# A change to a kernel

A Trainium2 kernel in raw Bass. Each change is traced through the code before it is run; then its result is given, and at the end why.

## The inputs

From the reference program:

~~~python
kernel_name = 'mk_decoder_preln_d1_seqx_r4_4657a9'
~~~

The reference program's inputs, by name, type and shape:

~~~text
x: float32 [8, 256, 512]
ctx_2048: float32 [8, 256, 512]
L0_attn_in_proj_w: float32 [10272, 512]
L0_attn_conv_w: float32 [6144, 1, 4]
L0_attn_conv_b: float32 [6144]
L0_attn_dt_bias: float32 [32]
L0_attn_A_log: float32 [32]
L0_attn_D: float32 [32]
L0_attn_norm_w: float32 [4096]
L0_attn_out_proj_w: float32 [512, 4096]
L0_ffn_gate_up_proj: float32 [4, 512, 1024]
L0_ffn_down_proj: float32 [4, 512, 512]
~~~

## The kernel

This version passes the check below. Parts that the changes do not touch are left out, as marked.

~~~python
from contextlib import ExitStack
import concourse.bass as bass
from concourse import mybir
F32 = mybir.dt.float32
F32R = mybir.dt.float32r
BF16 = mybir.dt.bfloat16
ALU = mybir.AluOpType
ACT = mybir.ActivationFunctionType
AX_X = mybir.AxisListType.X
P = 128
E = 512
KT = E // P
NB, S = 8, 256
TOK = NB * S
# ... lines 15 to 19 left out
G = 8
HPG = H // G
INNER = H * P
# ... lines 23 to 25 left out
CTAPS = 4
CP = CTAPS + 1
XH = 8
XD = S // XH
# ... lines 30 to 34 left out
def after(eng, sem, value):
    if isinstance(value, int) and value <= 0:
        return
    eng.wait_ge(sem, value)
def placed(eng, value):
    return value if isinstance(value, int) else eng.snap(value)
# ... lines 41 to 76 left out
def prepare(nc, sh, half):
    n = f"p{half}_"
    RING = 4
    with ExitStack() as ctx:
        def sb(name, shape, dt):
            return ctx.enter_context(nc.sbuf_tensor(n + name, shape, dt))
# ... lines 83 to 93 left out
        hi_ok, lo_ok = sh.sem(n + "hi_ready"), sh.sem(n + "lo_ready")
        with nc.Block() as block:
# ... lines 96 to 102 left out
            def _(pool):
                for i in range(2):
                    t = slice(i * HT // 2, (i + 1) * HT // 2)
# ... lines 106 to 108 left out
            def _(act):
                for t in range(HT):
                    act.wait_ge(turn_ok, t + 1)
                    act.activation(sh.x_hi[:, :, t * P:(t + 1) * P],
                                   turned[t % RING][:, :].rearrange("p (k c) -> p k c", k=KT),
                                   ACT.Copy).then_inc(hi_ok, 1)
            @block.vector
            def _(dve):
                for i in range(2):
# ... lines 118 to 125 left out
                    t = slice(half_tiles[0], half_tiles[-1] + 1)
                    dve.tensor_scalar(vare[:, t], mv[:, t, 1], LN_EPS, None, ALU.add).then_inc(vare_ok, 1)
                def lo(t):
                    dve.wait_ge(hi_ok, t + 1)
                    dve.tensor_tensor(sh.x_lo[:, :, t * P:(t + 1) * P],
                                      turned[t % RING][:, :].rearrange("p (k c) -> p k c", k=KT),
                                      sh.x_hi[:, :, t * P:(t + 1) * P].bitcast(F32),
                                      ALU.subtract).then_inc(lo_ok, 1)
                for t in range(HT):
                    dve.wait_ge(rstd_ok, 2 * t // HT + 1)
                    after(dve, turn_ok, t - RING + 1)
                    dve.tensor_scalar(xn[:, t % RING, :], x[:, t, :], mv[:, t, 0:1], rstd[:, t:t + 1],
                                      ALU.subtract, ALU.mult).then_inc(xn_ok, 1)
# ... lines 139 to 151 left out
class Finish:
    def __init__(self, nc, sh, ctx, half):
        n = f"f{half}_"
        def sb(name, shape, dt):
            return ctx.enter_context(nc.sbuf_tensor(n + name, shape, dt))
        self.sh, self.rows = sh, slice(half * HALF, (half + 1) * HALF)
# ... lines 158 to 171 left out
    def store_queries(self, sp):
        for i in range(2):
            sp.wait_ge(self.xn_ok, HT // 2 * (i + 1))
            t = slice(HT // 2 * i, HT // 2 * (i + 1))
# ... lines 176 to 192 left out
    def normalise(self, dve):
        dve.wait_ge(self.rstd_ok, 1)
        for t in range(HT):
            dve.tensor_scalar(self.xn[:, t, :], self.sh.acc[:, t, :], self.mv[:, t, 0:1], self.rstd[:, t:t + 1],
                              ALU.subtract, ALU.mult).then_inc(self.xn_ok, 1)
def in_proj(pe, bank, w_hi, w_lo, sh, q):
    t = slice(q * CHUNK, (q + 1) * CHUNK)
    for i, (w, x) in enumerate(((w_hi, sh.x_hi), (w_hi, sh.x_lo), (w_lo, sh.x_hi))):
        for k in range(KT):
            mm = pe.matmul(bank[:, :], w[:, k, :], x[:, k, t], start=(i == 0 and k == 0),
# ... lines 203 to 206 left out
def state_inputs(nc, sh, half):
# ... lines 208 to 210 left out
    with ExitStack() as ctx:
        def sb(name, shape, dt):
            return ctx.enter_context(nc.sbuf_tensor(n + name, shape, dt))
        def ps(name):
            return ctx.enter_context(nc.psum_tensor(n + name, [P, 512], F32))
        raw = sb("raw", [P, 2, 2, KT, P], F32)
# ... lines 217 to 251 left out
        csp_ok, cs_ok = sh.sem(n + "cumsum_ready"), sh.sem(n + "cumsum_copied")
# ... lines 253 to 255 left out
        before = Finish(nc, sh, ctx, half - 1) if half else None
        winv = sh.d_winT.rearrange("(k p) c -> p k c", p=P)
        def col(g, i):
            return 2 * INNER + i * G * P + g * P
        def cpar(g, i):
            return H + i * G + g
        def chunk(c):
            return slice(c % NQ * CHUNK, (c % NQ + 1) * CHUNK)
        def tokens(ap):
            return ap.rearrange("p (t h) -> p t h", h=H)
        with nc.Block() as block:
            @block.sync
            def _(sp):
                def load(g, r):
                    for i in range(2):
                        at = placed(sp, col(g, i))
                        after(sp, w_lo_ok, 2 * (g - 2) + i + 1)
                        sp.dma_start(raw[:, r, i, :, :], winv[:, :, bass.ds(at, P)]).then_inc(w_ld[r][i], 16)
                def store(g):
                    at = placed(sp, g)
                    sp.wait_ge(out_ok, 4 * (g + 1))
                    sp.dma_start(sh.d_cbt[bass.ds(at, 1), :, :].rearrange("g p c -> (g p) c"),
                                 cbt[:, :, :].rearrange("p b c -> p (b c)")).then_inc(cbt_st, 16)
                sp.dma_start(wdt[:, :, :], winv[:, :, 2 * INNER + 2 * G * P:]).then_inc(par_ld, 16)
# ... lines 280 to 290 left out
                sp.dma_start(sh.acc[:, :, :], sh.d_x.rearrange("(n p) e -> p n e", p=P)[
                    :, half * HT:(half + 1) * HT, :]).then_inc(acc_ld, 16)
                store(0)
                with sp.Fori(2, G // 2) as pair:
                    for r in range(2):
                        load(2 * pair + r, r)
                        store(2 * pair + r - 3)
                sp.wait_ge(chain, NCHAIN)
                sp.wait_ge(rows_set, 3)
                sp.dma_start(sh.d_seg[:, :, :], rows[:, :, :]).then_inc(rows_st, 16)
                for g in range(G - 3, G):
                    store(g)
                sp.wait_ge(cbt_st, 16 * G)
                sp.wait_ge(rows_st, 16)
                sp.wait_ge(acc_ld, 16)
            @block.gpsimd
            def _(pool):
                def low(g, r):
                    for i in range(2):
                        pool.wait_ge(w_hi_ok, 2 * g + i + 1)
                        pool.tensor_tensor(w_lo[:, r, i, :, :], raw[:, r, i, :, :],
                                           w_hi[:, r, i, :, :].bitcast(F32), ALU.subtract).then_inc(w_lo_ok, 1)
                pool.memset(tri[:, :, :], 1.0).then_inc(tri_ok, 1)
                low(0, 0)
                if before:
                    before.invert(pool)
                pool.wait_ge(tri_ok, 1)
                pool.affine_select(out=tri[:, 0, :], in_=tri[:, 0, :], compare_op=ALU.is_ge, fill=0.0,
                                   base=0, pattern=[[1, P]], channel_multiplier=-1).then_inc(tri_ok, 1)
                pool.affine_select(out=tri[:, 1, :], in_=tri[:, 1, :], compare_op=ALU.is_gt, fill=0.0,
                                   base=0, pattern=[[-1, P]], channel_multiplier=1).then_inc(tri_ok, 1)
                pool.memset(rows[:, 0:3, SEG_L:], 1.0).then_inc(rows_set, 1)
# ... lines 323 to 333 stand in the diff
                    pool.tensor_copy(rows[:, 3 + r, SEG_X:SEG_W], src[:, HALF:]).then_inc(chain, 1)
                    c += 2
                    pool.wait_ge(chain, c)
                    pool.tensor_tensor(rows[:, 3 + r, SEG_L:SEG_L + HALF], zero[:, :].broadcast_to([H, HALF]),
                                       rows[:, r, SEG_R:SEG_R + HALF], ALU.subtract).then_inc(chain, 1)
                    c += 1
                    if r < 2:
                        pool.tensor_tensor(dst[:, 0:HALF], src[:, 0:HALF], rows[:, r, SEG_R:SEG_R + HALF],
                                           ALU.subtract).then_inc(chain, 1)
                        pool.tensor_tensor(dst[:, HALF:], src[:, HALF:], rows[:, 3 + r, SEG_X:SEG_W],
                                           ALU.subtract).then_inc(chain, 1)
# ... lines 345 to 352 stand in the diff
            def _(pe):
                def products(g, r):
                    pe.wait_ge(bc_ok, NC * (g + 1))
                    for b in range(4):
                        t = b * S
                        pe.matmul(prod[b][:, 0:S], bc[:, r, 0, t:t + P], bc[:, r, 1, t:t + S], start=True, stop=True)
                        pe.matmul(prod[b][:, S:TRI], bc[:, r, 0, t + P:t + S], bc[:, r, 1, t + P:t + S],
                                  start=True, stop=True).then_inc(prod_ok, 1)
                def body(g, r, first=False, beside=lambda c: None):
                    for c in range(NC):
                        i, q = c // NQ, c % NQ
                        if q == 0:
                            pe.wait_ge(w_lo_ok, 2 * g + i + 1)
                        if not first:
                            pe.wait_ge(conv_ok, 3 * (NC * (g - 1) + c + 1))
                        in_proj(pe, pin[c], w_hi[:, r, i, :, :], w_lo[:, r, i, :, :], sh, q).then_inc(in_ok, 1)
                        beside(c)
                        if c == 2 and not first:
                            products(g - 1, 1 - r)
                def steps():
                    pe.wait_ge(wdtl_ok, 1)
                    for q in range(NQ):
                        for i, (w, x) in enumerate(((wdt_hi, sh.x_hi), (wdt_hi, sh.x_lo), (wdt_lo, sh.x_hi))):
                            for k in range(KT):
                                mm = pe.matmul(b_z[q][0:H, :], w[:, k, :], x[:, k, chunk(q)],
                                               start=(i == 0 and k == 0), stop=(i == 2 and k == KT - 1))
                        mm.then_inc(zp_ok, 1)
                def beside_first(c):
                    if c == 1:
                        pe.wait_ge(dt_ok, 1)
                        for t in range(HT):
                            mm = pe.transpose(b_dt[:, t * H:(t + 1) * H], dt[:, t * P:(t + 1) * P],
# ... lines 385 to 398 left out
                def beside_second(c):
                    if c == 2:
                        pe.wait_ge(cs_ok, 3)
# ... lines 402 to 404 left out
                with pe.Fori(1, G // 2) as pair:
                    for r in range(2):
                        body(2 * pair + r, r)
                products(G - 1, 1)
            @block.scalar
            def _(act):
                def split(g, r, i, load):
# ... lines 412 to 414 left out
                    act.activation(w_hi[:, r, i, :, :], raw[:, r, i, :, :], ACT.Copy).then_inc(w_hi_ok, 1)
# ... lines 416 to 419 left out
                def copy(g, b):
                    act.wait_ge(prod_ok, 4 * g + b + 1)
                    after(act, cbt_st, 16 * g)
                    act.activation(cbt[:, b, :], prod[b][:, 0:TRI], ACT.Copy).then_inc(out_ok, 1)
                def body(g, r, load, first=False, last=False):
                    for c in range(NC):
# ... lines 426 to 431 left out
                        act.activation(cb[:, c, :], pin[c][:, :], ACT.Identity,
                                       bias=sh.convp[:, bass.ds(j, 1), CTAPS],
                                       scale=sh.convp[:, bass.ds(j, 1), CTAPS - 1]).then_inc(tap_ok, 1)
                        if c:
                            tanh(g, r, c - 1)
                        elif not first:
# ... lines 438 to 443 left out
                        if c == NC - 1 and first:
                            for b in range(3):
                                act.wait_ge(csp_ok, b + 1)
                                act.activation(cs[:, 512 * b:512 * (b + 1)], b_cs[b][0:H, :], ACT.Copy).then_inc(
                                    cs_ok, 1)
                act.wait_ge(par_ld, 48)
                act.activation(wdt_hi[:, :, :], wdt[:, :, :], ACT.Copy).then_inc(wdt_ok, 1)
# ... lines 451 to 456 left out
                act.activation(az[:, :], az[:, :], ACT.Exp, scale=-1.0).then_inc(sp_ok, 1)
# ... lines 458 to 461 left out
                with act.Fori(1, G // 2 - 1) as pair:
                    body(2 * pair, 0, pair + 1)
                    body(2 * pair + 1, 1, pair + 2)
                body(G - 2, 0, G // 2)
                body(G - 1, 1, None, last=True)
                tanh(G - 1, 1, NC - 1)
                for b in range(4):
                    copy(G - 1, b)
            @block.vector
            def _(dve):
# ... lines 472 to 476 left out
                def body(g, r, first=False):
                    for c in range(NC):
# ... lines 479 to 489 left out
                        elif not first:
# ... lines 491 to 500 left out
                dve.tensor_tensor(wdt_lo[:, :, :], wdt[:, :, :], wdt_hi[:, :, :].bitcast(F32),
                                  ALU.subtract).then_inc(wdtl_ok, 1)
# ... lines 503 to 514 left out
                with dve.Fori(1, G // 2) as pair:
                    for r in range(2):
                        body(2 * pair + r, r)
                gated(G - 1, 1, NC - 1)
def state_space(nc, sh, half):
    n = f"s{half}_"
    NS = NQ * HPG
    NT = CHUNK // P
    NSTR = 3 * HPG
    RING = 4
# ... lines 525 to 531 left out
    SWAP = G // 2
    with ExitStack() as ctx:
        def sb(name, shape, dt):
            return ctx.enter_context(nc.sbuf_tensor(n + name, shape, dt))
        def ps(name):
            return ctx.enter_context(nc.psum_tensor(n + name, [P, 512], F32))
        raw = sb("raw", [P, RING, 512], F32)
# ... lines 539 to 564 left out
        scaled, hi_ok, lo_ok = sem("o_scaled"), sem("whi_ready"), sem("wlo_ready")
# ... lines 566 to 587 left out
        def known(first, s, d):
            return not first or s >= d
# ... lines 590 to 595 left out
        with nc.Block() as block:
            @block.sync
            def _(sp):
                def load(kind, t, g):
                    i = nth(kind, t, g)
                    slot = slot_of(kind, t)
                    at = placed(sp, head(g, t // 2) * P + (INNER if t % 2 == 0 else 0) if kind == "w" else
                                (HPG * g + t) * P * E)
                    if slot % 2 == 0:
                        after(sp, lo_ok, i - RING + 2)
                    if kind == "w":
                        sp.dma_start(raw[:, slot, :].rearrange("p (k c) -> p k c", k=KT),
                                     winv[:, :, bass.ds(at, P)]).then_inc(raw_ld[slot], 16)
                    else:
                        sp.dma_start(raw[:, slot, :], woutv[bass.ds(at, P * E)].rearrange("(p e) -> p e", e=E)).then_inc(
                            raw_ld[slot], 16)
                def load_seg(g, j, first):
                    at = placed(sp, HPG * g + j)
                    if not first:
                        sp.wait_ge(seg_ok, 2 * (NS * g - HPG + j + 1))
                    sp.dma_start(seg[32 * j:32 * j + 6, :],
                                 sh.d_seg[bass.ds(at, 1), :, :].rearrange("h r c -> (h r) c")).then_inc(
# ... lines 618 to 622 left out
                def step(g, s, first=False, last=False, tail=False, swap=False):
                    if tail:
# ... lines 625 to 641 left out
                walk(sp, step, NS, G, 0, swap=SWAP)
            @block.tensor
            def _(pe):
# ... lines 645 to 651 left out
                def project(g, u, s, i):
# ... lines 653 to 658 left out
                    t = slice(i * P, (i + 1) * P)
# ... lines 660 to 664 left out
                def exponents(k, g1, s1, fresh):
                    j, q = s1 % HPG, s1 // HPG
                    r = slice(32 * j, 32 * j + 6)
                    pe.wait_ge(seg_ld[j], 16 * (g1 + 1))
                    for b in range(2):
                        bank = b_seg[b]
# ... lines 671 to 673 left out
                        diag = bank[:, 0:2 * S].rearrange("p (a c) -> p a c", c=S)[:, :, 0:P]
                        pe.matmul(diag, sh.ident_b[:, :], sh.mask[:, :].unsqueeze(1).broadcast_to([P, 2, P]),
                                  start=True, stop=False, skip_group_check=True)
                        pe.matmul(bank[:, 0:P], seg[r, SEG_L + t:SEG_L + t + P], seg[r, t:t + P],
                                  start=False, stop=False, skip_group_check=True)
                        x = SEG_X + t // 2
                        pe.matmul(bank[:, P:S], seg[r, x:x + P], seg[r, t + P:t + S],
                                  start=False, stop=False, skip_group_check=True)
                        pe.matmul(bank[:, S:TRI], seg[r, SEG_L + t + P:SEG_L + t + S], seg[r, t + P:t + S],
                                  start=False, stop=True, skip_group_check=True).then_inc(seg_ok, 1)
                def step(g, s, first=False, last=False, tail=False):
                    k = NS * g + s
                    q = s // HPG
                    prev1 = known(first, s, 1) and not (tail and s >= 1)
                    if not tail:
                        pe.wait_ge(lo_ok, nth("w", 2 * (s % HPG) + 1, g) + 1)
                        if known(first, s, 2):
# ... lines 691 to 695 left out
                    if prev1:
                        g1, s1 = back(g, s, 1, NS)
                        pe.wait_ge(xs_ok, k)
                        if known(first, s, 2):
# ... lines 700 to 706 left out
                    if prev1:
                        if known(first, s, 2):
# ... lines 709 to 713 left out
                    if u is not None:
                        statistics(NS * G if tail else k, u)
                    for u, i in tiles(TILES, g, s, first):
                        project(g, u, s, i)
                    if known(first, s, 2) and not (tail and s >= 2):
# ... lines 719 to 721 left out
                        if known(first, s, 3):
# ... lines 723 to 731 left out
                walk(pe, step, NS, G, HPG + 2)
            @block.scalar
            def _(act):
                def split(kind, t, g, first):
                    i = nth(kind, t, g)
                    slot = slot_of(kind, t)
                    act.wait_ge(raw_ld[slot], 16 * (NSTR // RING * g + nth(kind, t, 0) // RING + 1))
                    if kind == "w":
# ... lines 740 to 742 left out
                        act.activation(w_hi[:, t, :, :], raw[:, slot, :].rearrange("p (k c) -> p k c", k=KT),
                                       ACT.Copy).then_inc(hi_ok, 1)
                    else:
                        if not first:
                            act.wait_ge(out_ok, NT * NQ * g)
                        act.activation(raw[:, slot, :], raw[:, slot, :], ACT.Copy,
                                       scale=sh.normw[:, bass.ds(HPG * g + t, 1)]).then_inc(scaled, 1)
                        act.wait_ge(scaled, HPG * g + t + 1)
                        act.activation(o_hi[:, t, :], raw[:, slot, :], ACT.Copy).then_inc(hi_ok, 1)
                def step(g, s, first=False, last=False, tail=False):
                    k = NS * g + s
                    if not tail:
                        act.wait_ge(hs_ok, k + 1)
                        if known(first, s, 1):
# ... lines 757 to 759 left out
                        act.activation(cb[:, :], b_hs[s % 2][:, :], ACT.Identity,
                                       bias=sh.convp[:, bass.ds(j, 1), CTAPS],
                                       scale=sh.convp[:, bass.ds(j, 1), CTAPS - 1]).then_inc(tap_ok, 1)
                        act.wait_ge(conv_ok, 3 * (k + 1))
                        if known(first, s, 4):
                            act.wait_ge(skip_ok, k - 3)
                        act.activation(xs[:, s % 4, :], cb[:, :], ACT.Tanh).then_inc(tanh_ok, 1)
                    if known(first, s, 1) and not (tail and s >= 1):
                        g1, s1 = back(g, s, 1, NS)
                        act.wait_ge(gate_ok, k)
                        if known(first, s, 3):
                            act.wait_ge(h_ok, k - 2)
                        act.activation(sg[:, s1 % 2, :], b_gate[:, :], ACT.Tanh, scale=0.5).then_inc(gtanh_ok, 1)
                        if known(first, s, 3):
# ... lines 774 to 777 left out
                    if not tail:
                        for kind, t, gg in splits(g, s, last):
                            split(kind, t, gg, first and gg is g)
                    if known(first, s, 2) and not (tail and s >= 2):
# ... lines 782 to 785 left out
                        act.activation(h_hi[:, s2 // HPG, s2 % HPG, :], hf[:, s2 % 2, :], ACT.Copy).then_inc(hhi_ok, 1)
                        if s2 % HPG:
                            if known(first, s, 3):
# ... lines 789 to 792 left out
                walk(act, step, NS, G, 2)
            @block.gpsimd
            def _(pool):
                def split(kind, t, g):
                    i = nth(kind, t, g)
                    pool.wait_ge(hi_ok, i + 1)
                    w, hi = (w_lo[:, t, :, :], w_hi[:, t, :, :]) if kind == "w" else (o_lo[:, t, :], o_hi[:, t, :])
                    src = raw[:, slot_of(kind, t), :]
                    if kind == "w":
                        src = src.rearrange("p (k c) -> p k c", k=KT)
                    pool.tensor_tensor(w, src, hi.bitcast(F32), ALU.subtract).then_inc(lo_ok, 1)
                def step(g, s, first=False, last=False, tail=False):
                    k = NS * g + s
                    if not tail:
# ... lines 807 to 813 left out
                    if known(first, s, 2) and not (tail and s >= 2):
                        g2, s2 = back(g, s, 2, NS)
                        pool.wait_ge(hhi_ok, k - 1)
                        pool.tensor_tensor(h_lo[:, s2 // HPG, s2 % HPG, :], hf[:, s2 % 2, :],
                                           h_hi[:, s2 // HPG, s2 % HPG, :].bitcast(F32), ALU.subtract).then_inc(
                            hlo_ok, 1)
                        u2, j2 = NQ * g2 + s2 // HPG, s2 % HPG
                        if j2 == 0:
                            if known(first, s, 2 + HPG):
# ... lines 823 to 825 left out
                        else:
                            pool.wait_ge(sq_ok, (HPG - 1) * u2 + j2)
                            if known(first, s, 3):
# ... lines 829 to 832 left out
                walk(pool, step, NS, G, 3)
            @block.vector
            def _(dve):
# ... lines 836 to 843 left out
                def step(g, s, first=False, last=False, tail=False, swap=False):
                    k = NS * g + s
                    if not tail:
# ... lines 847 to 855 left out
                    prev1 = known(first, s, 1) and not (tail and s >= 1)
                    if prev1:
# ... lines 858 to 860 left out
                        if known(first, s, 3):
# ... lines 862 to 866 left out
                    if not tail:
# ... lines 868 to 886 left out
                    if known(first, s, 2) and not (tail and s >= 2):
# ... lines 888 to 890 left out
                        if known(first, s, 4):
# ... lines 892 to 904 left out
                walk(dve, step, NS, G, HPG + 2, swap=SWAP)
def walk(eng, step, steps, rounds, tail, swap=None):
    for s in range(steps):
        step(0, s, first=True)
    start = 1
    if swap:
# ... lines 911 to 913 left out
        else:
            with eng.Fori(1, swap) as g:
# ... lines 916 to 920 left out
    if start < rounds - 1:
        with eng.Fori(start, rounds - 1) as g:
# ... lines 923 to 926 left out
    for s in range(tail):
        step(rounds, s, tail=True)
def cross_attention(nc, sh):
    n = "x_"
    NS = 4
    ROUNDS = TOK // P // NS
    HH = P // XD
    NM = KT * HH
    PARTS = 3
    PK = PARTS * XD
    LOW = (2, 1)
    SCALE = float(XD) ** -0.5
    with ExitStack() as ctx:
        def sb(name, shape, dt):
            return ctx.enter_context(nc.sbuf_tensor(n + name, shape, dt))
        sem = lambda name: sh.sem(n + name)
        raw = [sb("raw_q", [PK, HH, E], F32), sb("raw_k", [PK, HH, E], F32)]
        stack = [sb("stack_q", [P, NS, HH, E], F32R), sb("stack_k", [P, NS, HH, E], F32R)]
        vt = sb("vt", [P, 2, KT, P], F32)
        x1 = sb("x1", [P, 2, E], F32)
        pt = sb("pt", [P, KT, HH, E], F32)
        mx = sb("mx", [P, KT, HH], F32)
        mrest = sb("mrest", [P, 2, KT, HH], F32)
        mrow = sb("mrow", [P, KT, P], BF16)
        ssum = sb("ssum", [P, E], F32)
        rsum = sb("rsum", [P, E], F32)
        pv = sb("pv", [P, E], F32)
# ... lines 954 to 957 left out
        b_pv = ctx.enter_context(nc.psum_tensor(n + "b_pv", [P, 512], F32))
        b_sum = ctx.enter_context(nc.psum_tensor(n + "b_sum", [P, 512], F32))
        mrow_set, ones_set = sem("max_rows_cleared"), sem("stack_ones_set")
        raw_ld = [sem("raw_q_loaded"), sem("raw_k_loaded")]
        v_ld = [sem("v_loaded0"), sem("v_loaded1")]
        x1_ld = [sem("x1_loaded0"), sem("x1_loaded1")]
        hi_ok = [sem("q_hi_ready"), sem("k_hi_ready")]
        stack_ok = [sem("q_stack_ready"), sem("k_stack_ready")]
        s_ok, max_ok, part_ok = sem("scores_ready"), sem("maxima_ready"), sem("max_part_chain")
        m_ok, nm_ok = sem("max_turned"), sem("max_rows_ready")
        t_ok, exp_ok, pv_ok = sem("scores_t_ready"), sem("exp_ready"), sem("pv_ready")
        read_ok, recip_ok, scaled_ok, o_ok = sem("values_read"), sem("sums_inverted"), sem("values_scaled"), \
            sem("o_ready")
        o_st = sem("o_stored")
        NREC = 8
        NPART = 5
        src = [sh.d_qn, sh.d_ctx]
        before = Finish(nc, sh, ctx, 1)
        def known(first, s, d):
            return not first or s >= d
        def landed(g, s):
            return 16 * (NS // 2 * g + s // 2 + 1)
        with nc.Block() as block:
            @block.sync
            def _(sp):
                def step(g, s, first=False, last=False, tail=False, swap=False):
                    k = NS * g + s
                    if first and s == 1:
                        before.store_rows(sp)
                        before.store_queries(sp)
                    if swap and s == 0:
                        before.stored(sp)
                    if not tail:
# ... lines 991 to 997 stand in the diff
                    if known(first, s, 3):
                        g3, s3 = back(g, s, 3, NS)
                        to = placed(sp, (NS * g3 + s3) * P)
                        sp.wait_ge(o_ok, k - 2)
                        sp.dma_start(sh.d_x2[bass.ds(to, P), :], o[:, s3 % 2, :]).then_inc(o_st, 16)
                    if known(first, s, 1) and not (tail and s >= 1):
                        g1, s1 = back(g, s, 1, NS)
                        of = placed(sp, (NS * g1 + s1) * P)
                        sp.dma_start(vt[:, s1 % 2, :, :], sh.d_ctxT.rearrange("(i p) t -> p i t", p=P)[
                            :, :, bass.ds(of, P)]).then_inc(v_ld[s1 % 2], 16)
                        sp.dma_start(x1[:, s1 % 2, :], sh.d_x1[bass.ds(of, P), :]).then_inc(x1_ld[s1 % 2], 16)
                walk(sp, step, NS, ROUNDS, 3, swap=HT // NS)
                sp.wait_ge(o_st, 16 * NS * ROUNDS)
            @block.gpsimd
            def _(pool):
                pool.memset(mrow[:, :, :], 0.0).then_inc(mrow_set, 1)
                before.invert(pool)
                pool.wait_ge(before.rstd_ok, 1)
                def scale(g, s, k, first):
                    g3, s3 = back(g, s, 3, NS)
                    p3 = s3 % 2
                    pool.wait_ge(read_ok, 2 * (k - 2))
                    pool.wait_ge(recip_ok, NREC * (k - 2))
                    after(pool, o_st, 16 * (k - 3))
                    pool.tensor_tensor(o[:, p3, :], pv[:, :], rsum[:, :], ALU.mult).then_inc(scaled_ok, 1)
# ... lines 1023 to 1055 stand in the diff
                        pe.wait_ge(max_ok, NM * k)
                    pe.matmul(b_s[m % 3][:, :], stack[0][0:PK, s, i, j * P:(j + 1) * P], stack[1][0:PK, s, i, :],
                              start=True, stop=True).then_inc(s_ok, 1)
                def scores(k, s, first, ps, m):
# ... lines 1060 to 1065 stand in the diff
                              start=True, stop=True).then_inc(t_ok, 1)
                def values(k, g, s, first, ps, i):
                    pe.wait_ge(exp_ok, NM * (k - 1) + HH * (i + 1))
                    if i == 0:
                        g1, s1 = back(g, s, 1, NS)
                        pe.wait_ge(v_ld[s1 % 2], landed(g1, s1))
                        if known(first, s, 2):
                            pe.wait_ge(read_ok, 2 * (k - 1))
                    for h in range(HH):
                        c = slice(XD * h, XD * (h + 1))
                        pe.matmul(b_pv[c, :], vt[:, ps % 2, i, c], pt[:, i, h, :], start=(i == 0),
                                  stop=(i == KT - 1), tile_position=(0, XD * h))
                def sums(i):
                    for h in range(HH):
                        c = slice(XD * h, XD * (h + 1))
                        mm = pe.matmul(b_sum[c, :], sh.onesf[:, :], pt[:, i, h, :], start=(i == 0),
                                       stop=(i == KT - 1), tile_position=(0, XD * h))
                    mm.then_inc(pv_ok, 1)
                def step(g, s, first=False, last=False, tail=False):
# ... lines 1085 to 1095 stand in the diff
                        if old:
                            scores(k, s, first, ps, m)
                            if m % HH == HH - 1 and m > HH:
                                values(k, g, s, first, ps, m // HH - 1)
                            if m % HH == 1 and m > 2 * HH:
                                sums(m // HH - 2)
                    if old:
                        sums(KT - 2)
                    if not tail:
                        pe.wait_ge(part_ok, NPART * (k + 1))
                        if known(first, s, 1):
                            pe.wait_ge(nm_ok, HH * k)
                        for j in range(KT):
                            mm = pe.transpose(b_m[:, j, :], mrow[:, j, :], sh.ident_b[:, :])
                        mm.then_inc(m_ok, 1)
                    if old:
                        values(k, g, s, first, ps, KT - 1)
                        sums(KT - 1)
                walk(pe, step, NS, ROUNDS, 1)
            @block.scalar
            def _(act):
                def high(w, h, k, s, first):
                    if h == 0:
                        act.wait_ge(raw_ld[w], 16 * PARTS * (k + 1))
# ... lines 1120 to 1135 stand in the diff
                        if known(first, s, 1):
                            if known(first, s, 2) and h == 0:
                                act.wait_ge(pv_ok, KT * (k - 2) + i + 1)
# ... lines 1139 to 1146 stand in the diff
                        act.wait_ge(m_ok, k + 1)
                        for h in range(HH):
                            act.activation(stack[0][PK:, s, h, :], b_m[XD * h:XD * (h + 1), :, :].rearrange(
                                "p j c -> p (j c)"), ACT.Copy).then_inc(nm_ok, 1)
                for w in range(2):
                    for h in range(HH):
                        high(w, h, 0, 0, True)
                walk(act, step, NS, ROUNDS, 2)
            @block.vector
            def _(dve):
                def invert(k, piece):
                    if piece == 0:
                        dve.wait_ge(read_ok, 2 * k - 3)
                    c = slice(piece * E // NREC, (piece + 1) * E // NREC)
                    dve.reciprocal(rsum[:, c], ssum[:, c]).then_inc(recip_ok, 1)
                def step(g, s, first=False, last=False, tail=False):
                    k = NS * g + s
                    for m in range(NM):
                        if not tail:
                            i, j = m // KT, m % KT
                            dve.wait_ge(s_ok, NM * k + m + 1)
                            dve.tensor_reduce(mx[:, j, i:i + 1], b_s[m % 3][:, :], AX_X, ALU.max).then_inc(
                                max_ok, 1)
                        if known(first, s, 2) and 1 <= m <= NREC:
                            invert(k, m - 1)
                    if not tail:
                        dve.wait_ge(max_ok, NM * (k + 1))
                        if known(first, s, 1):
                            dve.wait_ge(m_ok, k)
                        part = [mrow[:, :, :].rearrange("p j (h c) -> p j h c", c=XD)[:, :, :, r] for r in range(3)]
                        c = NPART * k
                        dve.tensor_scalar(part[0], mx[:, :, :], -1.0, None, ALU.mult).then_inc(part_ok, 1)
                        dve.wait_ge(part_ok, c + 1)
                        dve.scalar_tensor_tensor(out=mrest[:, 0, :, :], in0=mx[:, :, :], scalar=-1.0, in1=part[0],
                                                 op0=ALU.mult, op1=ALU.subtract).then_inc(part_ok, 1)
                        dve.wait_ge(part_ok, c + 2)
                        dve.tensor_copy(part[1], mrest[:, 0, :, :]).then_inc(part_ok, 1)
                        dve.wait_ge(part_ok, c + 3)
                        dve.tensor_tensor(mrest[:, 1, :, :], mrest[:, 0, :, :], part[1], ALU.subtract).then_inc(
# ... lines 1186 to 1194 stand in the diff
    n = "m_"
    NS = FI // P
    NSTR = 3 * NS
    with ExitStack() as ctx:
        def sb(name, shape, dt):
            return ctx.enter_context(nc.sbuf_tensor(n + name, shape, dt))
        def ps(name):
            return ctx.enter_context(nc.psum_tensor(n + name, [P, 512], F32))
        sem = lambda name: sh.sem(n + name)
        RING = 4
        raw = sb("raw", [P, RING, 512], F32)
        w_hi = sb("w_hi", [P, 2 * NS, KT, P], F32R)
        w_lo = sb("w_lo", [P, 2 * NS, KT, P], F32R)
        d_hi = sb("d_hi", [P, NS, E], F32R)
        d_lo = sb("d_lo", [P, NS, E], F32R)
        x2 = sb("x2", [P, NE * KT, E], F32)
        e_hi = sb("e_hi", [P, 2, KT, CHUNK], F32R)
        e_lo = sb("e_lo", [P, 2, KT, CHUNK], F32R)
        stats = sb("stats", [P, NE * KT, 6], F32)
        mv = sb("mv", [P, NE * KT, 2], F32)
        vare = sb("vare", [P, NE * KT], F32)
        rstd = sb("rstd", [P, NE * KT], F32)
        xn = sb("xn", [P, 2, E], F32)
        tg = sb("tg", [P, CHUNK], F32)
        act_g = sb("act_g", [P, CHUNK], F32)
        mid = sb("mid", [P, 2, CHUNK], F32)
        i_hi = sb("i_hi", [P, 2, NS, CHUNK], F32R)
        i_lo = sb("i_lo", [P, 2, NS, CHUNK], F32R)
        b_g = [ps("b_g0"), ps("b_g1")]
        b_u = [ps("b_u0"), ps("b_u1")]
        b_o = [ps("b_o0"), ps("b_o1")]
        turned = [ps("turned0"), ps("turned1")]
        raw_ld = [sem(f"raw_loaded{i}") for i in range(RING)]
        hi_ok, lo_ok = sem("whi_ready"), sem("wlo_ready")
# ... lines 1229 to 1231 left out
        o_ok, add_ok, st_ok = sem("out_ready"), sem("added"), sem("stored")
# ... lines 1233 to 1239 left out
        with nc.Block() as block:
            @block.sync
            def _(sp):
# ... lines 1243 to 1245 left out
                def tile(g, t):
                    i = NSTR * g + t
                    if not isinstance(g, int) or i >= RING:
                        sp.wait_ge(lo_ok, i - RING + 1)
                    if t < 2 * NS:
                        c = (t // 2) * P + (t % 2) * FI
                        sp.dma_start(raw[:, t % RING, :].rearrange("p (k c) -> p k c", k=KT),
                                     winv[bass.ds(g, 1), :, :, c:c + P].rearrange("e p k c -> (e p) k c")).then_inc(
                            raw_ld[t % RING], 16)
                    else:
                        r = (t - 2 * NS) * P
                        sp.dma_start(raw[:, t % RING, :], sh.d_down[bass.ds(g, 1), r:r + P, :].rearrange(
# ... lines 1258 to 1274 left out
            def _(pe):
# ... lines 1276 to 1282 left out
                def down(g, s):
# ... lines 1284 to 1286 left out
                    for i in range(NS):
                        after(pe, add_ok, NS * g + i - 1)
                        t = slice(i * P, (i + 1) * P)
# ... lines 1290 to 1293 left out
                        mm.then_inc(o_ok, 1)
                def expert(g):
                    pe.wait_ge(elo_ok, KT * (g + 1))
                    for s in range(NS):
                        k = NS * g + s
                        for half, (bank, ok) in enumerate(((b_g, g_ok), (b_u, u_ok))):
# ... lines 1300 to 1302 left out
                            for m, (a, b) in enumerate(((w_hi, e_hi), (w_hi, e_lo), (w_lo, e_hi))):
                                for j in range(KT):
                                    mm = pe.matmul(bank[s % 2][:, :], a[:, w, j, :], b[:, g % 2, j, :],
# ... lines 1306 to 1318 left out
            def _(act):
                def split(g, t):
                    i = NSTR * g + t
                    act.wait_ge(raw_ld[t % RING], 16 * (NSTR // RING * g + t // RING + 1))
                    if t < 2 * NS:
                        if g:
                            act.wait_ge(u_ok if t % 2 else g_ok, NS * (g - 1) + t // 2 + 1)
                        act.activation(w_hi[:, t, :, :], raw[:, t % RING, :].rearrange("p (k c) -> p k c", k=KT),
                                       ACT.Copy).then_inc(hi_ok, 1)
                    else:
                        if g:
                            act.wait_ge(o_ok, NS * g)
                        act.activation(d_hi[:, t - 2 * NS, :], raw[:, t % RING, :], ACT.Copy).then_inc(hi_ok, 1)
                def high(t):
                    act.wait_ge(turn_ok, t + 1)
                    after(act, u_ok, NS * (t // KT - 1))
                    act.activation(parts(e_hi[:, t // KT % 2, :, :], t % KT),
                                   turned[t % 2][:, :].rearrange("p (k c) -> p k c", k=KT), ACT.Copy).then_inc(
# ... lines 1337 to 1343 left out
                for g in range(NE):
                    for s in range(NS):
# ... lines 1346 to 1348 left out
                        act.activation(tg[:, :], b_g[s % 2][:, :], ACT.Tanh, scale=0.5).then_inc(tanh_ok, 1)
# ... lines 1350 to 1353 left out
                        if g >= 2:
                            act.wait_ge(o_ok, NS * (g - 1))
                        act.activation(i_hi[:, g % 2, s, :], mid[:, s % 2, :], ACT.Copy, scale=0.5).then_inc(
# ... lines 1357 to 1367 left out
            def _(pool):
                def invert(e):
                    pool.wait_ge(vare_ok, e + 1)
                    t = slice(e * KT, (e + 1) * KT)
                    pool.tensor_tensor(rstd[:, t], vare[:, t], sh.neghalf[:, 0:KT], ALU.pow).then_inc(rstd_ok, 1)
                invert(0)
                for g in range(NE):
                    for t in range(NSTR):
                        if t == 6 and g + 1 < NE:
                            invert(g + 1)
                        pool.wait_ge(hi_ok, NSTR * g + t + 1)
                        if t < 2 * NS:
                            pool.tensor_tensor(w_lo[:, t, :, :],
                                               raw[:, t % RING, :].rearrange("p (k c) -> p k c", k=KT),
                                               w_hi[:, t, :, :].bitcast(F32), ALU.subtract).then_inc(lo_ok, 1)
                        else:
                            pool.tensor_tensor(d_lo[:, t - 2 * NS, :], raw[:, t % RING, :],
                                               d_hi[:, t - 2 * NS, :].bitcast(F32), ALU.subtract).then_inc(lo_ok, 1)
            @block.vector
            def _(dve):
                def add(g):
                    for i in range(NS):
                        dve.wait_ge(o_ok, NS * g + i + 1)
                        a = x2[:, g * KT + i, :]
                        dve.tensor_tensor(a, b_o[i % 2][:, :], a, ALU.add).then_inc(add_ok, 1)
                def statistics(e):
                    t = slice(e * KT, (e + 1) * KT)
# ... lines 1395 to 1402 left out
                def norm(t):
                    dve.wait_ge(rstd_ok, t // KT + 1)
                    after(dve, turn_ok, t - 1)
                    dve.tensor_scalar(xn[:, t % 2, :], x2[:, t, :], mv[:, t, 0:1], rstd[:, t:t + 1],
                                      ALU.subtract, ALU.mult).then_inc(xn_ok, 1)
                def low(t):
                    dve.wait_ge(ehi_ok, t + 1)
                    dve.tensor_tensor(parts(e_lo[:, t // KT % 2, :, :], t % KT),
                                      turned[t % 2][:, :].rearrange("p (k c) -> p k c", k=KT),
                                      parts(e_hi[:, t // KT % 2, :, :], t % KT).bitcast(F32),
                                      ALU.subtract).then_inc(elo_ok, 1)
                statistics(0)
                norm(0)
                for t in range(1, KT):
                    norm(t)
                    low(t - 1)
                low(KT - 1)
                statistics(1)
                for g in range(NE):
                    for s in range(NS):
# ... lines 1423 to 1427 left out
                        if g + 1 < NE:
                            for i in TURNS.get(s, ()):
                                low((g + 1) * KT + i)
# ... lines 1431 to 1436 left out
                        dve.scalar_tensor_tensor(out=i_lo[:, g % 2, s, :], in0=mid[:, s % 2, :], scalar=0.5,
                                                 in1=i_hi[:, g % 2, s, :].bitcast(F32), op0=ALU.mult,
                                                 op1=ALU.subtract).then_inc(ilo_ok, 1)
# ... lines 1440 to 1447 left out
def program(nc, x, ctx, ctxT, winT, conv, dtb, alog, D, normw, woutT, gu, down, out):
    with ExitStack() as ec:
# ... lines 1450 to 1460 left out
        def keep(stack, name, shape, dt):
            return stack.enter_context(nc.sbuf_tensor(name, shape, dt))
# ... lines 1463 to 1466 left out
        sh.d_cbt = nc.dram_tensor("cbt_rows", (G, P, 4 * TRI), F32, kind="Internal").ap()
# ... lines 1468 to 1473 left out
        sh.onesf = keep(ec, "onesf", [P, XD], F32)
        sh.ones_b = keep(ec, "ones_b", [P, P], BF16)
        sh.neghalf = keep(ec, "neghalf", [P, HT], F32)
        sh.convp = keep(ec, "convp", [P, (INNER + 2 * G * P) // P, CP], F32)
# ... lines 1478 to 1491 left out
def kernel(x, ctx_2048, L0_attn_in_proj_w, L0_attn_conv_w, L0_attn_conv_b, L0_attn_dt_bias, L0_attn_A_log,
# ... lines 1493 to 1500 left out
    groups = [g for first in range(G // HPG) for g in range(first, G, G // HPG)]
    heads = np.array([HPG * g + j for g in groups for j in range(HPG)])
    inner = (heads[:, None] * P + np.arange(P)).reshape(-1)
    conv_rows = np.concatenate([inner, np.arange(INNER, INNER + 2 * G * P)])
    in_rows = np.concatenate([inner, INNER + conv_rows, 2 * INNER + 2 * G * P + heads])
# ... lines 1506 to 1528 left out
~~~

## The check

Each version is built for the chip and then run in the instruction-level simulator with its race detector on. The run must end, and the outputs must be finite and agree with the reference within bounds. A version can fail by a data race, a semaphore race, a deadlock, NaN or inf, wrong values, a read of memory that it has not written, or a refusal by the build. The simulator fills memory that was never written with NaN and refuses most reads of bytes that still belong to an earlier tile.

## Change 1, to the kernel above

~~~diff
--- before.py
+++ after.py
@@ -323,11 +323,12 @@
                 pool.memset(rows[:, 3:6, 0:SEG_L], 1.0).then_inc(rows_set, 1)
                 pool.memset(zero[:, :], 0.0).then_inc(rows_set, 1)
                 low(1, 1)
-                low(2, 0)
                 pool.wait_ge(rows_set, 3)
-                pool.wait_ge(cs_ok, 3)
                 c = 0
                 for r in range(3):
+                    low(2 + r, r % 2)
+                    if r == 0:
+                        pool.wait_ge(cs_ok, 3)
                     src = cs if r % 2 == 0 else rest
                     dst = rest if r % 2 == 0 else cs
                     pool.tensor_copy(rows[:, r, SEG_R:SEG_R + HALF], src[:, 0:HALF]).then_inc(chain, 1)
@@ -345,8 +346,8 @@
                         c += 2
                         pool.wait_ge(chain, c)
                 assert c == NCHAIN
-                low(3, 1)
-                with pool.Fori(2, G // 2) as pair:
+                low(5, 1)
+                with pool.Fori(3, G // 2) as pair:
                     for r in range(2):
                         low(2 * pair + r, r)
             @block.tensor
@@ -991,7 +992,7 @@
                         at = placed(sp, k * P)
                         for w in range(2):
                             if known(first, s, 1):
-                                sp.wait_ge(stack_ok[w], k)
+                                sp.wait_ge(stack_ok[w], HH * k)
                             rows = src[w][bass.ds(at, P), :].rearrange("(h p) e -> p h e", p=XD)
                             for c in range(PARTS):
                                 sp.dma_start(raw[w][XD * c:XD * (c + 1), :, :], rows).then_inc(raw_ld[w], 16)
@@ -1023,33 +1024,37 @@
                     pool.wait_ge(scaled_ok, k - 2)
                     pool.wait_ge(x1_ld[p3], landed(g3, s3))
                     pool.tensor_tensor(o[:, p3, :], o[:, p3, :], x1[:, p3, :], ALU.add).then_inc(o_ok, 1)
+                def low(w, k, s):
+                    at = slice(XD * LOW[w], XD * (LOW[w] + 1))
+                    for h in range(HH):
+                        pool.wait_ge(hi_ok[w], HH * k + h + 1)
+                        st = stack[w][at, s, h, :]
+                        pool.tensor_tensor(st, raw[w][at, h, :], st.bitcast(F32), ALU.subtract).then_inc(
+                            stack_ok[w], 1)
                 def step(g, s, first=False, last=False, tail=False):
                     k = NS * g + s
                     if tail:
-                        pool.wait_ge(stack_ok[1], NS * ROUNDS)
+                        pool.wait_ge(stack_ok[1], HH * NS * ROUNDS)
                         scale(g, s, k, first)
                         return
-                    for w in range(2):
-                        if w and known(first, s, 3):
-                            pool.wait_ge(stack_ok[0], k + 1)
-                            scale(g, s, k, first)
-                            pool.wait_ge(o_ok, k - 2)
-                        pool.wait_ge(hi_ok[w], HH * (k + 1))
-                        if w:
-                            pool.wait_ge(stack_ok[0], k + 1)
-                        elif known(first, s, 1):
-                            pool.wait_ge(stack_ok[1], k)
-                        else:
-                            pool.wait_ge(mrow_set, 1)
-                        low = slice(XD * LOW[w], XD * (LOW[w] + 1))
-                        st = stack[w][low, s, :, :]
-                        pool.tensor_tensor(st, raw[w][low, :, :], st.bitcast(F32), ALU.subtract).then_inc(
-                            stack_ok[w], 1)
+                    if known(first, s, 1):
+                        pool.wait_ge(stack_ok[1], HH * k)
+                    else:
+                        pool.wait_ge(mrow_set, 1)
+                    low(0, k, s)
+                    pool.wait_ge(stack_ok[0], HH * (k + 1))
+                    if known(first, s, 3):
+                        scale(g, s, k, first)
+                        pool.wait_ge(o_ok, k - 2)
+                    low(1, k, s)
                 walk(pool, step, NS, ROUNDS, 3)
             @block.tensor
             def _(pe):
                 def maxima(k, s, first, m):
                     i, j = m // KT, m % KT
+                    if j == 0:
+                        for w in range(2):
+                            pe.wait_ge(stack_ok[w], HH * k + i + 1)
                     if m >= 3:
                         pe.wait_ge(max_ok, NM * k + m - 2)
                     elif m == 0 and known(first, s, 1):
@@ -1060,6 +1065,8 @@
                     i, h = m // HH, m % HH
                     if i == 0:
                         pe.wait_ge(nm_ok, HH * (k - 1) + h + 1)
+                        if h == 0 and first:
+                            pe.wait_ge(ones_set, k if k < NS - 1 else NS)
                     if known(first, s, 2) or m >= 2:
                         pe.wait_ge(exp_ok, NM * (k - 1) + m - 1)
                     pe.matmul(b_t[m % 2][:, :], stack[1][:, ps, h, i * P:(i + 1) * P], stack[0][:, ps, h, :],
@@ -1085,11 +1092,6 @@
                     k = NS * g + s
                     old = known(first, s, 1)
                     ps = (s - 1) % NS
-                    if not tail:
-                        for w in range(2):
-                            pe.wait_ge(stack_ok[w], k + 1)
-                        if first and s == 0:
-                            pe.wait_ge(ones_set, 1)
                     for m in range(NM):
                         if not tail:
                             maxima(k, s, first, m)
@@ -1120,16 +1122,17 @@
                         if known(first, s, NS):
                             act.wait_ge(t_ok, NM * (k - NS + 1))
                     act.activation(stack[w][0:PK, s % NS, h, :], raw[w][:, h, :], ACT.Copy).then_inc(hi_ok[w], 1)
-                def readout(k):
+                def readout(k, i):
                     act.wait_ge(pv_ok, KT * (k - 1))
                     if not isinstance(k, int) or k > 2:
                         act.wait_ge(scaled_ok, k - 2)
-                    act.activation(ssum[:, :], b_sum[:, :], ACT.Copy).then_inc(read_ok, 1)
-                    act.activation(pv[:, :], b_pv[:, :], ACT.Copy).then_inc(read_ok, 1)
+                    to, bank = ((ssum, b_sum), (pv, b_pv))[i]
+                    act.activation(to[:, :], bank[:, :], ACT.Copy).then_inc(read_ok, 1)
                 def step(g, s, first=False, last=False, tail=False):
                     k = NS * g + s
                     if tail and s == 1:
-                        readout(k)
+                        readout(k, 0)
+                        readout(k, 1)
                         return
                     for m in range(NM):
                         i, h = m // HH, m % HH
@@ -1139,8 +1142,8 @@
                             act.wait_ge(t_ok, NM * (k - 1) + m + 1)
                             act.activation(pt[:, i, h, :], b_t[m % 2][:, :], ACT.Exp, scale=SCALE).then_inc(
                                 exp_ok, 1)
-                        if m == 0 and known(first, s, 2):
-                            readout(k)
+                        if m in (0, 2) and known(first, s, 2):
+                            readout(k, m // 2)
                         if m % 2 and not tail and not (last and s == NS - 1):
                             high(m // (NM // 2), m // 2 % HH, k + 1, s + 1, first)
                     if not tail:
@@ -1186,9 +1189,10 @@
                             part_ok, 1)
                         dve.wait_ge(part_ok, c + 4)
                         dve.tensor_copy(part[2], mrest[:, 1, :, :]).then_inc(part_ok, 1)
+                        for slot in ((0,), (1,), (2, 3), ())[s] if first else ():
+                            dve.memset(stack[1][PK:, slot, :, :].bitcast(F32), 1.0).then_inc(ones_set, 1)
                 before.statistics(dve)
                 before.normalise(dve)
-                dve.memset(stack[1][PK:, :, :, :].bitcast(F32), 1.0).then_inc(ones_set, 1)
                 dve.wait_ge(mrow_set, 1)
                 walk(dve, step, NS, ROUNDS, 2)
 def experts(nc, sh):
~~~

### Trace

1. Hunks in order.
 - `state_inputs`, pool: `low(2,0)`, `low(3,1)` and `low(4,0)` move into the `r` loop, `low(5,1)` follows it, and the loop becomes `Fori(3, G // 2)`. Touches `w_lo`, `raw`, `w_lo_ok`, `w_hi_ok`, `cs_ok`, `chain`.
 - `cross_attention`, sp: the raw refill waits for `stack_ok[w]` at `HH * k`.
 - Pool: the low part is split per `h`, so `stack_ok` gains HH per step.
 - PE: `maxima` waits per `i`; `scores` waits for `ones_set`; the waits at the head of the step go.
 - Act: `readout(k, i)` is split, at m = 0 and m = 2. Touches `ssum`, `pv`, `b_sum`, `b_pv`, `read_ok`.
 - DVE: the memset of ones is split by slot into steps 0 to 2.

2. Constants: S = 256 and XH = 8 give XD = 32. KT = 4, HH = 128/32 = 4, NM = 16, PK = 96, NS = 4, ROUNDS = 16/4 = 4. G = 8.

3. Coverage of `low` in `state_inputs`. The old order was 0, 1, 2, chain, 3, then 4 to 7. The new one is 0, 1, 2 (r=0, slot 0), 3 (r=1, slot 1), 4 (r=2, slot 0), 5 (slot 1), and pair 3 gives 6 and 7. Each group appears once, in order, with slot g % 2. The values `2 * g + i + 1` therefore still name the right increments of `w_lo_ok`.

4. Can the chain now block on something that waits for the chain? `low(3,1)` needs the split of group 3, and `low(4,0)` that of group 4. sp's `load(4)` needs `w_lo_ok` 2*(4-2)+2 = 6, which is `low(2,0)`, issued before the `cs_ok` wait. Ahead of it sp runs `store(0)`, which needs `out_ok` 4: products of group 0 from PE's body(1), needing only low(0) and low(1). `load(5)` needs 8, that is `low(3)`, and follows `store(1)` (`out_ok` 8, from body(2), needing low(2)). `load(6)` needs 10, given by `low(4)`. The only printed wait on `chain` outside pool is sp's, after its own loop. PE's body(3) needs low(3), already issued before pool waits in low(4). The act split lines are partly left out; from its calls, group g+1 is split during body(g), so group 4 comes with body(3). No printed cycle.

5. Data of the chain. `cs` is first read at r = 0, after `pool.wait_ge(cs_ok, 3)`, which still precedes the `tensor_copy`. Later trips are covered by the same wait. At r = 1 `cs` is overwritten by pool; the write now comes later than before, behind `low(3,1)`. The `rows_set` wait still precedes the copies, and `c` does not count the lows, so the assertion stands.

6. Pool lows in cross attention. For k = 0: wait `mrow_set`, then h = 0..3 wait `hi_ok[0]` 1..4 and raise `stack_ok[0]` to 4; the wait for `HH * 1` follows; then w = 1 likewise. At k = 5 the waits are `stack_ok[1]` 20, `hi_ok[0]` 21..24, `stack_ok[0]` 24. The last step ends at 64, the tail's `HH * NS * ROUNDS`. Each piece reads only `raw[w][at, h, :]` and `stack[w][at, s, h, :]`, which act's `high` wrote under the awaited `hi_ok` count. Partitions start at 64 and 32, as before.

7. Are partial counts of `stack_ok` meaningful? All increments come from pool. The Trainium skill's GPSIMD page says an instruction completes only when all eight cores finish, and each core takes instructions in turn, so instruction N cannot complete after N+1. Count HH*k+i+1 therefore implies piece i of step k.

8. Raw refill: load k waits for HH*k, so all four lows of step k-1 are complete; each waited for its `high`, so act's reads of raw are finished as well. An unscaled `k` would have been the race; `HH * k` closes it.

9. PE `maxima`: at m = 0, 4, 8, 12 (j = 0) it waits for both tensors at HH*k+1..+4, then reads `stack[..][0:PK, s, i, ...]` for that i only. By m = 12 rows 0:PK of the whole slot are covered, so `scores` on slot k in step k+1 needs no further wait on `stack_ok`. The removed waits are replaced.

10. Ones rows. DVE raises `ones_set` to 1 (slot 0) at the end of step 0, 2 (slot 1) at step 1, 4 (slots 2 and 3) at step 2. PE at k = 1 reads slot 0 after waiting 1; k = 2 reads slot 1 after 2; k = 3 reads slot 2 after 4; k = 4 reads slot 3, covered by that 4. The wait sits at i = 0, h = 0, ahead of the first matmul on `stack[1][:, ps, h, ...]`. `maxima` reads only partitions below 96, and act and pool write only below 96, so the late memset meets nobody. It begins at partition 96, on a quadrant boundary. It follows `part[2]`'s copy without depending on it, and PE's step k transposes wait for `part_ok` and `nm_ok`, not for this memset; no cycle.

11. Readout. Entering step k, `read_ok` is 2(k-2); the `ssum` copy at m = 0 makes it 2k-3, exactly what `invert` awaits, and the `pv` copy at m = 2 makes 2(k-1). PE's `values(..., 0)` comes at m = 7 and waits for 2(k-1) before writing `b_pv`; `sums(0)` at m = 9 follows in the same PE stream, so neither bank is overwritten early. Could PE stall before act reaches m = 2? Act's exp m = 2 needs `scores(2)`, which needs exp_ok for m = 0 only. PE's `maxima` at m = 3 onward needs `max_ok`, and DVE's m = 1 invert needs only the first copy. These advance.

12. WAR on `ssum` and `pv`: both halves wait `scaled_ok` k-2, meaning pool's scale in step k, after `recip_ok` NREC*(k-2), has read `pv` and `rsum`. That scale precedes `low(1, k)` and needs read and reciprocal results of step k-1. PE's step k maxima need low(1,k), which needs DVE step k-1, not step k. No cycle.

13. Tail: act at k = 16 reads out at m = 0 and 2, at k = 17 both halves; total 2*16 = 32. DVE at k = 17 waits 31; pool at k = 18 waits 32. The counts meet.

14. Weighing: no fault found. The riskiest new access is PE's scores matmul on the freshly set ones rows, closed by `pe.wait_ge(ones_set, k if k < NS - 1 else NS)`. What remains is the partly hidden act order against pool's chain. The forecast is a pass.

Verdict before the run: it passes the check (chance of passing: 88 in 100).

### Result

The version passed the check.

## Why change 1 passed

A near version failed with a data race:

~~~text
RaceCondition: Single-core race (core 0)
READ(x_stack_k) without proper synchronization with prior op WRITE(x_stack_k) which is DVE instruction #1805, but this READ is only synchronized with DVE instructions through #1804.
Prior Instruction I-16137 : DVE Memset out=[dt.float32@x_stack_k_set+792576:[[8192, 32], [1, 2048]]] mode=Const constant=1065353216  update:S[x_stack_ones_set]++1
[cut]
~~~

From that version to this one:

~~~diff
--- before.py
+++ after.py
@@ -1066,6 +1066,6 @@
                     if i == 0:
                         pe.wait_ge(nm_ok, HH * (k - 1) + h + 1)
-                        if h == 0 and isinstance(k, int) and k <= NS:
-                            pe.wait_ge(ones_set, k)
+                        if h == 0 and first:
+                            pe.wait_ge(ones_set, k if k < NS - 1 else NS)
                     if known(first, s, 2) or m >= 2:
                         pe.wait_ge(exp_ok, NM * (k - 1) + m - 1)
@@ -1190,6 +1190,6 @@
                         dve.wait_ge(part_ok, c + 4)
                         dve.tensor_copy(part[2], mrest[:, 1, :, :]).then_inc(part_ok, 1)
-                        if first:
-                            dve.memset(stack[1][PK:, s, :, :].bitcast(F32), 1.0).then_inc(ones_set, 1)
+                        for slot in ((0,), (1,), (2, 3), ())[s] if first else ():
+                            dve.memset(stack[1][PK:, slot, :, :].bitcast(F32), 1.0).then_inc(ones_set, 1)
                 before.statistics(dve)
                 before.normalise(dve)
~~~

The riskiest place is the ones rows of `stack[1][PK:, ...]`, now set inside the walk instead of before it. The PE reads slot `(s - 1) % NS` one step late, so slot 3 is read at k = 4. That falls in `eng.Fori(start, rounds - 1)` with start 1, because the PE walk has no swap, and there `k` is not a Python int.

The near version set slot 3 in step 3 and waited only under `isinstance(k, int) and k <= NS`. At k = 4 that test is false, so no wait is emitted. The message agrees: a row is 8192 elements, 792576 = 96 * 8192 + 3 * 2048, so the memset starts at partition 96, slot 3. The reader was ordered only through #1804, one instruction before it, likely the `part[2]` copy.

The passing version sets slots 2 and 3 together in step 2, by `((0,), (1,), (2, 3), ())[s]`. The PE waits `k if k < NS - 1 else NS`, which is 4 at k = 3, while `first` still holds and `k` is an int. Queue order on the PE then covers slot 3's read at k = 4.

The rule comes from the code and the message: a wait guarded by `isinstance(k, int)` is not emitted inside the dynamic loop, where `k` is not a Python int.

On a chip. No chip run of this version is shown, and a pass in the simulator leaves that open.

The trace in hindsight. The forecast was right. Step 10 decided it: the waits 1, 2, 4 at k = 1, 2, 3 recount correctly, and "k = 4 reads slot 3, covered by that 4" is the point the near version lost. It did not say that `first` is what keeps `k` an int.

One wording in step 10 is false: "act and pool write only below 96". Act also writes `stack[0][PK:, s, h, :]`, rows from 96 up; for `stack[1]`, the tensor being set, the claim holds.

The counts in steps 6, 11, 12 and 13 recount correctly. Step 4 rested partly on left-out lines (act's split order); the pass settles that for the simulator.

To carry over. When a one-time write before a loop is spread over its first steps, find the step that first reads each slot, and check that an earlier wait of the reading engine already covers the write, or that the step's own wait is still emitted when it runs inside the dynamic loop, where the step number is not a Python int.
